# A change to a kernel

A Trainium2 kernel in raw Bass. Each change is traced through the code before it is run; then its result is given, and at the end why.

## The inputs

From the reference program:

~~~python
kernel_name = 'mk_adj_resnorm_d1_adj_r2_b98219'
_drawn_inputs = setup_inputs
def setup_inputs(seed: int=0):
    np.random.seed(seed)
    _w = jnp.asarray
    def _rec_inputs():
        import jax
        import jax.numpy as jnp
        _gk = jax.random.key(seed)
        x = -8.776e-05 + 1 * jax.random.normal(jax.random.fold_in(_gk, 1), (10000, 128), jnp.float32)
        _a = jax.random.bernoulli(jax.random.fold_in(_gk, 2), 0.0016, (10000, 10000))
        _a = jnp.logical_or(_a, jnp.eye(10000, dtype=bool))
        _af = _a.astype(jnp.float32)
        _af = _af * jax.random.uniform(jax.random.fold_in(_gk, 3), (10000, 10000), jnp.float32, 0.05, 1)
        adj = _af
        return (x, adj)
    x, adj = _rec_inputs()
    def _L0_gnn_setup():
        import jax, jax.numpy as jnp
        import numpy as np
        N_USER = 10000
        N_ITEM = 10000
        HID = 128
        key = jax.random.key(seed)
        k1, k2, k3, k4, k5, k6, k7 = jax.random.split(key, 7)
        scale = 1.0 / np.sqrt(HID)
        return {'user_feat': jax.random.normal(k1, (N_USER, HID), dtype=jnp.float32), 'item_feat': jax.random.normal(k2, (N_ITEM, HID), dtype=jnp.float32), 'adj': jax.random.uniform(k3, (N_USER, N_ITEM), dtype=jnp.float32), 'W_item': jax.random.uniform(k4, (HID, HID), dtype=jnp.float32, minval=-scale, maxval=scale), 'b_item': jax.random.uniform(k5, (HID,), dtype=jnp.float32, minval=-scale, maxval=scale), 'W_user': jax.random.uniform(k6, (HID, HID), dtype=jnp.float32, minval=-scale, maxval=scale), 'b_user': jax.random.uniform(k7, (HID,), dtype=jnp.float32, minval=-scale, maxval=scale)}
    _L0_gnn_all = _L0_gnn_setup()
    _L0_gnn_in = {k: v for k, v in _L0_gnn_all.items() if k in ('item_feat', 'W_item', 'b_item', 'W_user', 'b_user')}
    del _L0_gnn_all
    return {'x': x, 'adj': adj, 'L0_gnn_item_feat': _L0_gnn_in['item_feat'], 'L0_gnn_W_item': _L0_gnn_in['W_item'], 'L0_gnn_b_item': _L0_gnn_in['b_item'], 'L0_gnn_W_user': _L0_gnn_in['W_user'], 'L0_gnn_b_user': _L0_gnn_in['b_user']}
def setup_inputs(seed=0):
    import zlib
    import numpy as np
    out = dict(_drawn_inputs(seed))
    spreads = {}
    factors = {}
    for name, (base, spread) in spreads.items():
        noise = np.random.default_rng([zlib.crc32(name.encode()), seed]).standard_normal(out[name].shape)
        drawn = base * np.exp(spread * noise) if base else spread * noise
        out[name] = jnp.asarray(drawn.astype(out[name].dtype))
    for name, factor in factors.items():
        out[name] = (out[name] * factor).astype(out[name].dtype)
    return out
~~~

## The kernel

This version passes the check below. Parts that the changes do not touch are left out, as marked.

~~~python
from contextlib import ExitStack
from dataclasses import dataclass
import concourse.bass as bass
from concourse import mybir
F32 = mybir.dt.float32
F32R = mybir.dt.float32r
ALU = mybir.AluOpType
ACT = mybir.ActivationFunctionType
P = 128
SQ = 32
QUADS = P // SQ
BANDS = 512 // SQ
N_USER = 10000
N_ITEM = 10000
HID = 128
EPS = 1e-5
WIDE = 512
NARROW = N_USER % WIDE
GROUPS = N_USER // WIDE + 1
LOOP_PAIRS = (GROUPS - 4) // 2
BLOCKS = WIDE // P
FULL = N_ITEM // P
TAIL = N_ITEM - FULL * P
USER = FULL
PER_TILE = 4
TILES = (FULL + 2) // PER_TILE
LAST = TILES - 1
LAST_FULL = FULL - LAST * PER_TILE
NARROW_PER_TILE = PER_TILE * WIDE // NARROW
NARROW_TILES = (FULL + 2) // NARROW_PER_TILE + 1
AT_USER, AT_FULL = 1, 2
PACK_HI, PACK_LO, PACK_HI_AGAIN = 0, 32, 64
PACKS = (PACK_HI, PACK_LO, PACK_HI_AGAIN)
HALVES = ((0, 2), (2, PER_TILE))
STEPS = TILES + 1
ADJ_RING = 5
PART_RING = 4
H_PS_RING = 4
WARM = 5
OWN_SLOTS = 6
GUEST_FROM = 3
GUESTS = (ADJ_RING - GUEST_FROM) * PER_TILE
ITEM_SLOTS = OWN_SLOTS + GUESTS
ITEM_LOADS = ((0, 1), (1, 2), (2, 3), (3, 4), (4, 6), (6, 8), (8, 10), (10, 14), (14, 18), (18, 20))
FIRST_ITEMS = (0, P)
ITEM_RANGES = [(max(a * PER_TILE * P, P), min(b * PER_TILE * P, N_ITEM)) for a, b in ITEM_LOADS]
HALVES_BEFORE = 9
HIGH_HALF_AFTER = (11, 13)
LOW_HALF_AFTER = (13, 15)
EARLY_BLOCKS = 16
LATE_BLOCK_AFTER = {3: 16, 5: 17, 7: 18, 9: 19}
TAIL_AFTER_ADD = 16
POOL_LOWS = 9
LOW_BLOCKS_FROM = 4
@dataclass(frozen=True)
class EpilogueAt:
    relu: int
    add_x: int
    turn: int
    sums: int
    gather_sums: int
    total: int
    spread_mean: int
    square: int
    sum_squares: int
    gather_squares: int
    total_squares: int
    std: int
    rstd: int
    spread_rstd: int
BESIDE_WIDE = EpilogueAt(relu=4, add_x=5, turn=6, sums=7, gather_sums=8, total=9, spread_mean=10, square=12,
                         sum_squares=13, gather_squares=14, total_squares=15, std=15, rstd=16, spread_rstd=17)
BESIDE_NARROW = EpilogueAt(relu=4, add_x=5, turn=5, sums=5, gather_sums=6, total=6, spread_mean=7, square=9,
                           sum_squares=9, gather_squares=10, total_squares=10, std=11, rstd=11, spread_rstd=11)
LOAD_X_AT = 10
STORE_AT = 2
def later(g, n):
    return not isinstance(g, int) or g >= n
def narrow(g):
    return isinstance(g, int) and g == GROUPS - 1
def width(g):
    return NARROW if narrow(g) else WIDE
def tiles(g):
    return NARROW_TILES if narrow(g) else TILES
def last(g):
    return tiles(g) - 1
def tile_places(g, t):
    n = NARROW_PER_TILE if narrow(g) else PER_TILE
    return range(n) if t < last(g) else range(AT_FULL, AT_FULL + FULL - last(g) * n)
def epilogue_at(g):
    return BESIDE_NARROW if narrow(g) else BESIDE_WIDE
def tile_of(ring, slot, g):
    u = width(g)
    if u == WIDE:
        return ring[:, slot]
    flat = ring[:, slot].rearrange("p c u -> p (c u)")
    return flat[:, 0:NARROW_PER_TILE * u].rearrange("p (c u) -> p c u", u=u)
def blocks(g):
    return -(-width(g) // P)
def adj_count(g, t):
    return g * 16 * (TILES // ADJ_RING) + 16 * (t // ADJ_RING + 1)
def steps_to(g, t):
    if t < 0:
        return steps_to(g - 1, TILES + t)
    return g * STEPS + t + 2 + (1 if t == last(g) else 0)
def full_chunks(t):
    return PER_TILE if t < LAST else LAST_FULL
def chunk(g, t, c):
    n = NARROW_PER_TILE if narrow(g) else PER_TILE
    if t < last(g):
        return t * n + c
    return USER if c == AT_USER else t * n + c - AT_FULL
def parts(g, t):
    steps = steps_to(g, t)
    if t == last(g):
        return [(range(AT_USER, AT_FULL), steps - 1), (tile_places(g, t), steps)]
    if t == 0 and not later(g, 1):
        return [(range(*HALVES[0]), steps - 1), (range(*HALVES[1]), steps)]
    return [(tile_places(g, t), steps)]
def gnn_kernel(nc, adj_t, adj_tail, x_t, adj_narrow, tail_narrow, x_narrow, item_t, w_item_t, bias_w_user, out, out_last):
    with ExitStack() as ctx:
        def sb(name, shape, dt=F32):
            return ctx.enter_context(nc.sbuf_tensor(name, shape, dt))
        def psum(name, shape):
            return ctx.enter_context(nc.psum_tensor(name, shape, F32))
        def sem(name):
            return ctx.enter_context(nc.semaphore(name))
# ... lines 128 to 130 left out
        tail_in = sb("tail_in", [P, WIDE])
        tail_pack = sb("tail_pack", [P, WIDE], F32R)
        xg = sb("xg", [P, WIDE])
        h_hi = sb("h_hi", [P, USER + 1, HID], F32R)
        with nc.sbuf_tensor("h_full", [P, USER + 1, HID], F32) as h_full:
            pass
        h_lo = sb("h_lo", [P, USER + 1, HID], F32R)
        h_pack = sb("h_pack", [P, HID], F32R)
        h_tail = sb("h_tail", [P, HID])
        items = sb("items", [P, OWN_SLOTS, PER_TILE * P])
        w_item = sb("w_item", [P, HID])
        w_all = sb("w_all", [P, 2 * HID + 1])
        eps = sb("eps", [P, 1])
        ident = sb("ident", [P, P])
        part = sb("part", [P, BANDS])
        gathered = sb("gathered", [SQ, QUADS, BANDS])
        total = sb("total", [SQ, BANDS])
        std_32 = sb("std_32", [SQ, BANDS])
# ... lines 149 to 151 left out
        stats = sb("stats", [P, blocks(GROUPS - 1), 6])
        moments = sb("moments", [P, blocks(GROUPS - 1), 2])
        std = sb("std", [P, blocks(GROUPS - 1)])
        rstd = sb("rstd", [P, blocks(GROUPS - 1)])
        shift = sb("shift", [P, blocks(GROUPS - 1)])
        items_tail = sb("items_tail", [P, P])
        z_t = items[:, 0, :]
        z_b = items[:, 1, :].rearrange("p (n j) -> p n j", j=SQ)
        normed_last = items[:, 1, :].rearrange("p (b n) -> p b n", b=BLOCKS)
        centred = items[:, 2, :].rearrange("p (n j) -> p n j", j=SQ)
        squares = items[:, 3, :].rearrange("p (n j) -> p n j", j=SQ)
        bias_item = w_all[:, 0:HID]
        w_user = w_all[:, HID:2 * HID]
        bias_user = w_all[:, 2 * HID:2 * HID + 1]
        acc = [psum(f"acc{i}", [P, 512]) for i in range(2)]
        z_ps = psum("z_ps", [P, BLOCKS, HID])
        h_ps = [psum(f"h_ps{i}", [P, PER_TILE, HID]) for i in range(H_PS_RING)]
        adj_landed = [sem(f"adj_landed{i}") for i in range(ADJ_RING)]
        half_landed = sem("half_landed")
        item_landed = [sem(f"item_landed{i}") for i in range(len(ITEM_LOADS))]
        items_tail_made = sem("items_tail_made")
        tail_landed = sem("tail_landed")
        x_landed = sem("x_landed")
        w_item_landed = sem("w_item_landed")
        first_items_landed = sem("first_items_landed")
        weights_landed = sem("weights_landed")
        out_stored = sem("out_stored")
# ... lines 179 to 181 left out
        tail_in_zeroed = sem("tail_in_zeroed")
        pads_ready = sem("pads_ready")
        h_product = sem("h_product")
        h_full_made = sem("h_full_made")
# ... lines 186 to 188 left out
        h_lo_made = sem("h_lo_made")
        h_lo_made_dve = sem("h_lo_made_dve")
        h_pack_made = sem("h_pack_made")
        hi_made = sem("hi_made")
        lo_made = sem("lo_made")
        tile_done = sem("tile_done")
        relu_done = sem("relu_done")
        z_added = sem("z_added")
        z_turned = sem("z_turned")
        summed = sem("summed")
        gathered_in = sem("gathered_in")
        totalled = sem("totalled")
        mean_spread = sem("mean_spread")
# ... lines 202 to 210 left out
        shift_done = sem("shift_done")
        out_ready = sem("out_ready")
        def item_tiles(t, cols):
            at = t % ITEM_SLOTS
            if at < OWN_SLOTS:
                return items[:, :, :].rearrange("p s n -> p (s n)")[:, at * PER_TILE * P:at * PER_TILE * P + cols]
            slot, at = divmod(at - OWN_SLOTS, PER_TILE)
            return adj[:, GUEST_FROM + slot].rearrange("p c u -> p (c u)")[:, at * WIDE:at * WIDE + cols]
        def item_load(t):
            return [a <= t < b for a, b in ITEM_LOADS].index(True)
        def item_rows(first, end):
            return item_t[P * first:P * end].rearrange("(p n) -> p n", p=P)
        block = ctx.enter_context(nc.Block())
        @block.sync
        def _(sp):
            def load_items(n):
                a, b = ITEM_LOADS[n]
                if b > ITEM_SLOTS:
                    sp.wait_ge(h_product, b - ITEM_SLOTS)
                first, end = ITEM_RANGES[n]
                skip = first - a * PER_TILE * P
                slots = item_tiles(a, skip + end - first)
                sp.dma_start(slots[:, skip:], item_rows(first, end)).then_inc(item_landed[n], 16)
            def load_adj(g, t):
                if later(g, 1) or t >= ADJ_RING:
                    sp.wait_ge(lo_made, steps_to(g, t - ADJ_RING))
                elif t >= GUEST_FROM:
                    sp.wait_ge(h_product, OWN_SLOTS + (t - GUEST_FROM + 1) * PER_TILE)
                places = tile_places(g, t)
                k = chunk(g, t, places[0])
                u = width(g)
                tail_rows = adj_tail[g] if u == WIDE else tail_narrow
                first, n = P * k * u, len(places)
                rows = (adj_t[g] if u == WIDE else adj_narrow)[first:first + P * n * u]
                if t == last(g):
                    if not later(g, 1):
                        sp.wait_ge(tail_in_zeroed, 1)
                    for at in PACKS:
                        sp.dma_start(tail_in[at:at + TAIL, 0:u], tail_rows).then_inc(tail_landed, 16)
                sp.dma_start(tile_of(adj, t % ADJ_RING, g)[:, places[0]:places[-1] + 1, :],
                             rows.rearrange("(p c u) -> p c u", p=P, u=u)).then_inc(adj_landed[t % ADJ_RING], 16)
            def load_first_half(half):
                a, b = HALVES[half]
                rows = adj_t[0, 0:P * PER_TILE * WIDE].rearrange("(p c u) -> p c u", p=P, u=WIDE)
                sp.dma_start(adj[:, 0, a:b, :], rows[:, a:b, :]).then_inc(adj_landed[0] if half else half_landed, 16)
            def load_x(g):
                if later(g, 1):
                    sp.wait_ge(z_added, g)
                u = width(g)
                sp.dma_start(xg[:, 0:u], x_t[g] if u == WIDE else x_narrow).then_inc(x_landed, 16)
            def store(g):
                sp.wait_ge(out_ready, g + 1)
                if isinstance(g, int) and g == GROUPS - 1:
                    n = blocks(g)
                    sp.dma_start(out_last, normed_last[:, 0:n, :]).then_inc(out_stored, 16)
                else:
                    sp.dma_start(out[g], items[:, 1, :]).then_inc(out_stored, 16)
            def load_group(g):
                for t in range(tiles(g)):
                    if t == STORE_AT and later(g, 2):
                        store(g - 2)
                    if t == LOAD_X_AT:
                        load_x(g)
                    load_adj(g, t)
            sp.dma_start(w_item[:, :], w_item_t).then_inc(w_item_landed, 16)
            for n in range(len(ITEM_LOADS)):
                if n == HALVES_BEFORE:
                    load_first_half(0)
                    load_first_half(1)
                load_items(n)
            for t in range(1, TILES):
                if t == LOAD_X_AT:
                    load_x(0)
                load_adj(0, t)
            load_group(1)
            with sp.Fori(1, LOOP_PAIRS + 1) as i:
                load_group(2 * i)
                load_group(2 * i + 1)
# ... lines 289 to 291 left out
            store(GROUPS - 1)
            sp.wait_ge(out_stored, 16 * GROUPS)
        @block.tensor
        def _(pe):
            def warm_up():
                ones = nc.const_aps.tensor(1.0, [P, P], F32)
                for b in range(WARM):
                    nc.tensor.matmul(z_ps[:, b % BLOCKS, :], ones, ones, start=True, stop=True)
# ... lines 300 to 314 left out
            def tile_product(g, t, parity):
                s = t % PART_RING
                u = width(g)
                into = acc[parity][:, 0:u]
                high, low = tile_of(adj_hi, s, g), tile_of(adj_lo, s, g)
                for places, steps in parts(g, t):
                    pe.wait_ge(hi_made, steps)
                    for c in places:
                        k = chunk(g, t, c)
                        nc.tensor.matmul(into, h_hi[:, k, :], high[:, c, :], start=(k == 0), stop=False)
                        nc.tensor.matmul(into, h_lo[:, k, :], high[:, c, :], start=False, stop=False)
                    pe.wait_ge(lo_made, steps)
                    if t == last(g) and AT_USER in places:
                        nc.tensor.matmul(into, h_pack[:, :], tail_pack[:, 0:u], start=False, stop=False)
                    for c in places:
                        k = chunk(g, t, c)
                        mm = nc.tensor.matmul(into, h_hi[:, k, :], low[:, c, :], start=False, stop=(k == FULL - 1))
                mm.then_inc(tile_done, 1)
            def turn_back(g):
                pe.wait_ge(z_added, g + 1)
                for b in range(blocks(g)):
                    mm = nc.tensor.transpose(z_ps[:, b, :], z_t[:, b * P:b * P + P], ident[:, :])
                mm.then_inc(z_turned, 1)
            def group(g, parity):
                if later(g, 2):
                    pe.wait_ge(relu_done, g - 1)
                for t in range(tiles(g)):
                    tile_product(g, t, parity)
            warm_up()
            pe.wait_ge(w_item_landed, 16)
            for t in range(TILES):
                project_items(t)
            for t in range(TILES):
                if t == LAST:
                    pe.wait_ge(w_lo_made, 1)
                    pe.wait_ge(h_pack_made, 1)
                if t < POOL_LOWS:
                    pe.wait_ge(h_lo_made, t + 1)
                else:
                    pe.wait_ge(h_lo_made_dve, t + 1 - POOL_LOWS)
                tile_product(0, t, 0)
            pe.wait_ge(pads_ready, 1)
            group(1, 1)
            with pe.Fori(1, LOOP_PAIRS + 1) as i:
                group(2 * i, 0)
                group(2 * i + 1, 1)
            group(GROUPS - 2, 0)
            group(GROUPS - 1, 1)
            turn_back(GROUPS - 1)
        @block.scalar
        def _(act):
            def split_hi(g, t):
                a, s = t % ADJ_RING, t % PART_RING
                u = width(g)
                places = tile_places(g, t)
                into, source = tile_of(adj_hi, s, g), tile_of(adj, a, g)
                if later(g, 1) or t >= PART_RING:
                    act.wait_ge(tile_done, g * TILES + t - PART_RING + 1)
                if t == last(g):
                    act.wait_ge(tail_landed, 16 * len(PACKS) * (g + 1))
                    nc.scalar.copy(tail_pack[:, 0:u], tail_in[:, 0:u])
                    act.wait_ge(x_landed, 16 * (g + 1))
                    nc.scalar.copy(into[:, AT_USER, :], xg[:, 0:u]).then_inc(hi_made, 1)
                act.wait_ge(adj_landed[a], adj_count(g, t))
                nc.scalar.copy(into[:, places[0]:places[-1] + 1, :],
                               source[:, places[0]:places[-1] + 1, :]).then_inc(hi_made, 1)
            def split_hi_half(half):
                a, b = HALVES[half]
                act.wait_ge(adj_landed[0] if half else half_landed, 16)
                nc.scalar.copy(adj_hi[:, 0, a:b, :], adj[:, 0, a:b, :]).then_inc(hi_made, 1)
            def split_h(t):
                n = full_chunks(t)
                act.wait_ge(h_full_made, t + 1)
                if t == LAST:
                    nc.scalar.copy(h_pack[:, :], h_tail[:, :])
                k = t * PER_TILE
                nc.scalar.copy(h_hi[:, k:k + n, :], h_full[:, k:k + n, :]).then_inc(h_hi_made, 1)
            def relu(g, parity):
                act.wait_ge(tile_done, g * TILES + tiles(g))
                if later(g, 1):
                    act.wait_ge(z_turned, g)
                u = width(g)
                nc.scalar.activation(z_t[:, 0:u], acc[parity][:, 0:u], ACT.Relu,
                                     bias=bias_user).then_inc(relu_done, 1)
            def gather(n):
                act.wait_ge(summed, n)
                if later(n, 2):
                    act.wait_ge(totalled, n - 1)
                for q in range(QUADS):
                    ins = nc.scalar.copy(gathered[:, q, :], part[q * SQ:q * SQ + SQ, :])
                ins.then_inc(gathered_in, 1)
            def spread_mean(g):
                act.wait_ge(totalled, 2 * g + 1)
                if later(g, 1):
                    act.wait_ge(centred_made, g)
                for q in range(QUADS):
                    ins = nc.scalar.mul(minus_mean[q * SQ:q * SQ + SQ, :], total[:, :], -1.0 / HID)
                ins.then_inc(mean_spread, 1)
            def square(g):
                act.wait_ge(centred_made, g + 1)
                if later(g, 1):
                    act.wait_ge(summed, 2 * g)
                nc.scalar.activation(squares, centred, ACT.Square).then_inc(squared, 1)
            def deviation_32(g):
                act.wait_ge(totalled, 2 * g + 2)
                if later(g, 1):
                    act.wait_ge(rstd_32_done, g)
                nc.scalar.activation(std_32[:, :], total[:, :], ACT.Sqrt, bias=eps[0:SQ, 0:1],
                                     scale=1.0 / HID).then_inc(std_32_done, 1)
            def spread_rstd(g):
                act.wait_ge(rstd_32_done, g + 1)
                if later(g, 1):
                    act.wait_ge(out_ready, g)
                for q in range(QUADS):
                    ins = nc.scalar.copy(rstd_all[q * SQ:q * SQ + SQ, :], rstd_32[:, :])
                ins.then_inc(rstd_spread, 1)
            def deviation_last():
                act.wait_ge(moments_done, 1)
                nc.scalar.activation(std[:, :], moments[:, :, 1], ACT.Sqrt, bias=eps[:, 0:1]).then_inc(std_done, 1)
            def normalise_last(g):
                act.wait_ge(shift_done, 1)
                act.wait_ge(out_stored, 16 * g)
                for b in range(blocks(g)):
                    ins = nc.scalar.activation(normed_last[:, b, :], z_ps[:, b, :], ACT.Identity,
                                               bias=shift[:, b:b + 1], scale=rstd[:, b:b + 1])
                ins.then_inc(out_ready, 1)
            def group(g, parity):
                at = epilogue_at(g)
                for t in range(tiles(g)):
                    split_hi(g, t)
                    if t == at.relu:
                        relu(g - 1, 1 - parity)
                    if t == at.gather_sums:
                        gather(2 * (g - 1) + 1)
                    if t == at.spread_mean:
                        spread_mean(g - 1)
                    if t == at.square:
                        square(g - 1)
                    if t == at.gather_squares:
                        gather(2 * (g - 1) + 2)
                    if t == at.std:
                        deviation_32(g - 1)
                    if t == at.spread_rstd:
                        spread_rstd(g - 1)
            act.dma_start(item_tiles(0, P), item_rows(*FIRST_ITEMS)).then_inc(first_items_landed, 16)
            act.dma_start(w_all[:, :], bias_w_user).then_inc(weights_landed, 16)
            for t in range(EARLY_BLOCKS):
                split_h(t)
                if t in HIGH_HALF_AFTER:
                    split_hi_half(HIGH_HALF_AFTER.index(t))
            for t in range(1, TILES):
                if t == LAST:
                    act.wait_ge(weights_landed, 16)
                    nc.scalar.copy(h_hi[:, USER, :], w_user).then_inc(w_hi_made, 1)
                split_hi(0, t)
                if t in LATE_BLOCK_AFTER:
                    split_h(LATE_BLOCK_AFTER[t])
            act.wait_ge(pads_ready, 1)
            group(1, 1)
            with act.Fori(1, LOOP_PAIRS + 1) as i:
                group(2 * i, 0)
                group(2 * i + 1, 1)
            group(GROUPS - 2, 0)
            group(GROUPS - 1, 1)
            relu(GROUPS - 1, 1)
            deviation_last()
            normalise_last(GROUPS - 1)
        @block.gpsimd
        def _(pool):
            nc.gpsimd.memset(ident[:, :], 0.0).then_inc(ident_zeroed, 1)
            pool.wait_ge(ident_zeroed, 1)
            nc.gpsimd.affine_select(out=ident[:, :], in_=ident[:, :], compare_op=ALU.not_equal, fill=1.0,
                                    base=0, pattern=[[-1, P]], channel_multiplier=1).then_inc(ident_ready, 1)
            nc.gpsimd.memset(items_tail[:, :], 0.0).then_inc(items_tail_zeroed, 1)
            for t in range(POOL_LOWS):
                n = full_chunks(t)
                k = t * PER_TILE
                pool.wait_ge(h_hi_made, t + 1)
                nc.gpsimd.tensor_tensor(h_lo[:, k:k + n, :], h_full[:, k:k + n, :],
                                        h_hi[:, k:k + n, :].bitcast(F32), ALU.subtract).then_inc(h_lo_made, 1)
            again = slice(PACK_HI_AGAIN, PACK_HI_AGAIN + TAIL)
            pool.wait_ge(h_lo_made, POOL_LOWS)
            pool.wait_ge(h_hi_made, TILES)
            nc.gpsimd.tensor_tensor(h_pack[again, :], h_tail[again, :],
                                    h_pack[again, :].bitcast(F32), ALU.subtract).then_inc(h_pack_made, 1)
            pool.wait_ge(h_pack_made, 1)
            pool.wait_ge(w_hi_made, 1)
            nc.gpsimd.tensor_tensor(h_lo[:, USER, :], w_user, h_hi[:, USER, :].bitcast(F32),
                                    ALU.subtract).then_inc(w_lo_made, 1)
            def centre_and_scale(g):
                pool.wait_ge(z_turned, g + 1)
                pool.wait_ge(mean_spread, g + 1)
                if later(g, 1):
                    pool.wait_ge(out_ready, g)
                nc.gpsimd.tensor_tensor(centred, z_b, minus_mean[:, :, None].to_broadcast([P, BANDS, SQ]),
                                        ALU.add).then_inc(centred_made, 1)
                pool.wait_ge(centred_made, g + 1)
                pool.wait_ge(rstd_spread, g + 1)
                nc.gpsimd.tensor_tensor(z_b, centred, rstd_all[:, :, None].to_broadcast([P, BANDS, SQ]),
                                        ALU.mult).then_inc(out_ready, 1)
            centre_and_scale(0)
            with pool.Fori(1, LOOP_PAIRS + 1) as i:
                centre_and_scale(2 * i - 1)
                centre_and_scale(2 * i)
            centre_and_scale(GROUPS - 3)
            centre_and_scale(GROUPS - 2)
        @block.vector
        def _(dve):
            def add_item_bias(t):
                n = full_chunks(t)
                k = t * PER_TILE
                dve.wait_ge(h_product, t + 1)
                if t == LAST:
                    nc.vector.tensor_tensor(h_tail[:, :], h_ps[t % H_PS_RING][:, n, :], bias_item, ALU.add)
                nc.vector.tensor_tensor(h_full[:, k:k + n, :], h_ps[t % H_PS_RING][:, 0:n, :],
                                        bias_item[:, None, :].to_broadcast([P, n, HID]),
                                        ALU.add).then_inc(h_full_made, 1)
            def copy_items_tail():
                dve.wait_ge(items_tail_zeroed, 1)
                dve.wait_ge(item_landed[item_load(LAST)], 16)
                cols = (FULL - LAST * PER_TILE) * P
                landed = item_tiles(LAST, cols + TAIL)[:, cols:cols + TAIL]
                packs = items_tail[:, 0:len(PACKS) * PACK_LO].rearrange("p (n c) -> p n c", c=PACK_LO)[:, :, 0:TAIL]
                nc.vector.tensor_copy(packs, landed[:, None, :].to_broadcast([P, len(PACKS), TAIL])).then_inc(
                    items_tail_made, 1)
            def split_h_lo(t):
                n = full_chunks(t)
                k = t * PER_TILE
                dve.wait_ge(h_hi_made, t + 1)
                nc.vector.tensor_tensor(h_lo[:, k:k + n, :], h_full[:, k:k + n, :],
                                        h_hi[:, k:k + n, :].bitcast(F32), ALU.subtract).then_inc(h_lo_made_dve, 1)
            def split_lo(g, t):
                a, s = t % ADJ_RING, t % PART_RING
                u = width(g)
                places = tile_places(g, t)
                into, high, source = tile_of(adj_lo, s, g), tile_of(adj_hi, s, g), tile_of(adj, a, g)
                if t == last(g):
                    low = slice(PACK_LO, PACK_LO + TAIL)
                    dve.wait_ge(hi_made, steps_to(g, t) - 1)
                    nc.vector.tensor_tensor(tail_pack[low, 0:u], tail_in[low, 0:u],
                                            tail_pack[low, 0:u].bitcast(F32), ALU.subtract)
                    nc.vector.tensor_tensor(into[:, AT_USER, :], xg[:, 0:u], high[:, AT_USER, :].bitcast(F32),
                                            ALU.subtract).then_inc(lo_made, 1)
                dve.wait_ge(hi_made, steps_to(g, t))
                nc.vector.tensor_tensor(into[:, places[0]:places[-1] + 1, :], source[:, places[0]:places[-1] + 1, :],
                                        high[:, places[0]:places[-1] + 1, :].bitcast(F32),
                                        ALU.subtract).then_inc(lo_made, 1)
            def split_lo_half(half):
                a, b = HALVES[half]
                dve.wait_ge(hi_made, half + 1)
                nc.vector.tensor_tensor(adj_lo[:, 0, a:b, :], adj[:, 0, a:b, :],
                                        adj_hi[:, 0, a:b, :].bitcast(F32), ALU.subtract).then_inc(lo_made, 1)
            def add_x(g):
                dve.wait_ge(relu_done, g + 1)
                u = width(g)
                nc.vector.tensor_tensor(z_t[:, 0:u], z_t[:, 0:u], xg[:, 0:u], ALU.add).then_inc(z_added, 1)
            def turn(g):
                dve.wait_ge(z_added, g + 1)
                if later(g, 1):
                    dve.wait_ge(out_stored, 16 * g)
                nc.vector.transpose(items[:, 1, :], z_t).then_inc(z_turned, 1)
            def sum_bands(g):
                dve.wait_ge(z_turned, g + 1)
                if later(g, 1):
                    dve.wait_ge(gathered_in, 2 * g)
                nc.vector.tensor_reduce(part[:, :], z_b, mybir.AxisListType.X, ALU.add).then_inc(summed, 1)
            def sum_square_bands(g):
                dve.wait_ge(squared, g + 1)
                dve.wait_ge(gathered_in, 2 * g + 1)
                nc.vector.tensor_reduce(part[:, :], squares, mybir.AxisListType.X, ALU.add).then_inc(summed, 1)
            def total_sums(g):
                dve.wait_ge(gathered_in, 2 * g + 1)
                if later(g, 1):
                    dve.wait_ge(std_32_done, g)
                nc.vector.tensor_reduce(total[:, :], gathered[:, :, :].rearrange("p q n -> p n q"),
                                        mybir.AxisListType.X, ALU.add).then_inc(totalled, 1)
            def total_squares(g):
                dve.wait_ge(gathered_in, 2 * g + 2)
                dve.wait_ge(mean_spread, g + 1)
                nc.vector.tensor_reduce(total[:, :], gathered[:, :, :].rearrange("p q n -> p n q"),
                                        mybir.AxisListType.X, ALU.add).then_inc(totalled, 1)
            def reciprocal_32(g):
                dve.wait_ge(std_32_done, g + 1)
                if later(g, 1):
                    dve.wait_ge(rstd_spread, g)
                nc.vector.reciprocal(rstd_32[:, :], std_32[:, :]).then_inc(rstd_32_done, 1)
            def statistics_last(g):
                dve.wait_ge(z_turned, g + 1)
                for b in range(blocks(g)):
                    ins = nc.vector.bn_stats(stats[:, b, :], z_ps[:, b, :])
                ins.then_inc(stats_done, 1)
            def aggregate_last(g):
                dve.wait_ge(stats_done, 1)
                dve.nop(nofuse=True)
                for b in range(blocks(g)):
                    ins = nc.vector.bn_aggr(moments[:, b, :], stats[:, b, :])
                ins.then_inc(moments_done, 1)
            def reciprocal_last():
                dve.wait_ge(std_done, 1)
                nc.vector.reciprocal(rstd[:, :], std[:, :]).then_inc(rstd_done, 1)
            def mean_shift_last():
                dve.wait_ge(rstd_done, 1)
                nc.vector.scalar_tensor_tensor(out=shift[:, :], in0=moments[:, :, 0], scalar=-1.0,
                                               in1=rstd[:, :], op0=ALU.mult, op1=ALU.mult).then_inc(shift_done, 1)
            def group(g):
                at = epilogue_at(g)
                for t in range(tiles(g)):
                    split_lo(g, t)
                    if t == at.add_x:
                        add_x(g - 1)
                    if t == at.turn:
                        turn(g - 1)
                    if t == at.sums:
                        sum_bands(g - 1)
                    if t == at.total:
                        total_sums(g - 1)
                    if t == at.sum_squares:
                        sum_square_bands(g - 1)
                    if t == at.total_squares:
                        total_squares(g - 1)
                    if t == at.rstd:
                        reciprocal_32(g - 1)
            nc.vector.memset(tail_in[:, :], 0.0).then_inc(tail_in_zeroed, 1)
            nc.vector.memset(eps[:, :], EPS).then_inc(pads_ready, 1)
            dve.wait_ge(weights_landed, 16)
            for t in range(TILES):
                add_item_bias(t)
                if t == TAIL_AFTER_ADD:
                    copy_items_tail()
                if t in LOW_HALF_AFTER:
                    split_lo_half(LOW_HALF_AFTER.index(t))
            for t in range(1, TILES):
                split_lo(0, t)
                if t >= LOW_BLOCKS_FROM and POOL_LOWS + t - LOW_BLOCKS_FROM < TILES:
                    split_h_lo(POOL_LOWS + t - LOW_BLOCKS_FROM)
            group(1)
            with dve.Fori(1, LOOP_PAIRS + 1) as i:
                group(2 * i)
                group(2 * i + 1)
            group(GROUPS - 2)
            group(GROUPS - 1)
            add_x(GROUPS - 1)
            statistics_last(GROUPS - 1)
            aggregate_last(GROUPS - 1)
            reciprocal_last()
            mean_shift_last()
def kernel(x, adj, L0_gnn_item_feat, L0_gnn_W_item, L0_gnn_b_item, L0_gnn_W_user, L0_gnn_b_user):
    import numpy as np
    import concourse.bacc as bacc
    from concourse.bass_utils import run_bass_kernel_spmd
    full = FULL * P
    wide = N_USER - NARROW
    adj, x = np.asarray(adj), np.asarray(x)
    def in_tiles(chunks, per_tile):
        return np.concatenate([chunks[:, :, c:c + per_tile].reshape(len(chunks), -1)
                               for c in range(0, FULL, per_tile)], axis=1)
    items = np.asarray(L0_gnn_item_feat).T
    groups = adj[:wide].reshape(GROUPS - 1, WIDE, N_ITEM)
    arrays = {
        "adj_t": in_tiles(groups[:, :, :full].reshape(GROUPS - 1, WIDE, FULL, P).transpose(0, 3, 2, 1), PER_TILE),
        "adj_tail": np.ascontiguousarray(groups[:, :, full:].transpose(0, 2, 1)),
        "x_t": np.ascontiguousarray(x[:wide].reshape(GROUPS - 1, WIDE, HID).transpose(0, 2, 1)),
        "adj_narrow": in_tiles(adj[wide:, :full].reshape(1, NARROW, FULL, P).transpose(0, 3, 2, 1), NARROW_PER_TILE)[0],
        "tail_narrow": np.ascontiguousarray(adj[wide:, full:].T),
        "x_narrow": np.ascontiguousarray(x[wide:].T),
        "item_t": np.concatenate([items[:, a:b].ravel() for a, b in [FIRST_ITEMS, *ITEM_RANGES]]),
        "w_item_t": np.ascontiguousarray(np.asarray(L0_gnn_W_item).T),
        "bias_w_user": np.concatenate([np.broadcast_to(np.asarray(L0_gnn_b_item), (P, HID)),
                                       np.asarray(L0_gnn_W_user).T, np.asarray(L0_gnn_b_user)[:, None]], axis=1),
    }
    nc = bacc.Bacc("TRN2", target_bir_lowering=False, num_devices=1)
    args = [nc.dram_tensor(n, v.shape, mybir.dt.from_np(v.dtype), kind="ExternalInput").ap() for n, v in arrays.items()]
    out = nc.dram_tensor("out", (GROUPS - 1, P, WIDE), F32, kind="ExternalOutput").ap()
    out_last = nc.dram_tensor("out_last", (P, blocks(GROUPS - 1), HID), F32, kind="ExternalOutput").ap()
    gnn_kernel(nc, *args, out, out_last)
    r = run_bass_kernel_spmd(nc, [arrays], core_ids=[0])
    got = r.results[0]["out"].reshape(GROUPS - 1, QUADS, SQ, BANDS, SQ).transpose(0, 3, 2, 1, 4)
    last = r.results[0]["out_last"].transpose(1, 0, 2).reshape(-1, HID)[:NARROW]
    return np.concatenate([got.reshape(wide, HID), last])
~~~

## The check

Each version is built for the chip and then run in the instruction-level simulator with its race detector on. The run must end, and the outputs must be finite and agree with the reference within bounds. A version can fail by a data race, a semaphore race, a deadlock, NaN or inf, wrong values, a read of memory that it has not written, or a refusal by the build. The simulator fills memory that was never written with NaN and refuses most reads of bytes that still belong to an earlier tile. The race detector takes semaphore waits and drains, with what follows from them, as order. Queue order serves between TensorE's matmuls and transposes, except in the row-tile case below; on another engine it does not order a compute instruction's write after an earlier compute instruction's read, whatever the distance. It also counts as data races, when nothing orders them, two engines on one PSUM bank and 32-partition quadrant, reads included; two matmuls from different row tiles of one tiling mode into one bank and quadrant; and two Pool instructions in which different Q7 cores both read or both write the same 16 partitions, the cores being counted from each operand's start partition. A wait on an engine's compute instruction covers its earlier compute instructions. Most reads of SBUF or PSUM bytes last written under another tensor's name are refused, padding included.

## Change 1, to the kernel above

~~~diff
--- before.py
+++ after.py
@@ -54,8 +54,7 @@
 LOW_BLOCKS_FROM = 4
 @dataclass(frozen=True)
 class EpilogueAt:
-    relu: int
-    add_x: int
+    finish: int
     turn: int
     sums: int
     gather_sums: int
@@ -68,12 +67,18 @@
     std: int
     rstd: int
     spread_rstd: int
-BESIDE_WIDE = EpilogueAt(relu=4, add_x=5, turn=6, sums=7, gather_sums=8, total=9, spread_mean=10, square=12,
+BESIDE_WIDE = EpilogueAt(finish=4, turn=6, sums=7, gather_sums=8, total=9, spread_mean=10, square=12,
                          sum_squares=13, gather_squares=14, total_squares=15, std=15, rstd=16, spread_rstd=17)
-BESIDE_NARROW = EpilogueAt(relu=4, add_x=5, turn=5, sums=5, gather_sums=6, total=6, spread_mean=7, square=9,
+BESIDE_NARROW = EpilogueAt(finish=4, turn=5, sums=5, gather_sums=6, total=6, spread_mean=7, square=9,
                            sum_squares=9, gather_squares=10, total_squares=10, std=11, rstd=11, spread_rstd=11)
 LOAD_X_AT = 10
 STORE_AT = 2
+PIECES = ((0, P), (P, NARROW))
+PIECE_BLOCKS = ((0,), (1, 2))
+BIAS_ROW = TAIL
+PACKED_ROWS = TAIL + 1
+BIAS_ROWS = (PACK_HI + BIAS_ROW, PACK_HI_AGAIN + BIAS_ROW)
+BIAS_BEFORE = 6
 def later(g, n):
     return not isinstance(g, int) or g >= n
 def narrow(g):
@@ -117,7 +122,7 @@
     if t == 0 and not later(g, 1):
         return [(range(*HALVES[0]), steps - 1), (range(*HALVES[1]), steps)]
     return [(tile_places(g, t), steps)]
-def gnn_kernel(nc, adj_t, adj_tail, x_t, adj_narrow, tail_narrow, x_narrow, item_t, w_item_t, bias_w_user, out, out_last):
+def gnn_kernel(nc, adj_t, adj_tail, x_t, adj_narrow, tail_narrow, x_narrow, item_t, w_item_t, bias_w_user, b_user, out, out_last):
     with ExitStack() as ctx:
         def sb(name, shape, dt=F32):
             return ctx.enter_context(nc.sbuf_tensor(name, shape, dt))
@@ -139,7 +144,7 @@
         h_tail = sb("h_tail", [P, HID])
         items = sb("items", [P, OWN_SLOTS, PER_TILE * P])
         w_item = sb("w_item", [P, HID])
-        w_all = sb("w_all", [P, 2 * HID + 1])
+        w_all = sb("w_all", [P, 2 * HID])
         eps = sb("eps", [P, 1])
         ident = sb("ident", [P, P])
         part = sb("part", [P, BANDS])
@@ -157,15 +162,15 @@
         items_tail = sb("items_tail", [P, P])
         z_t = items[:, 0, :]
         z_b = items[:, 1, :].rearrange("p (n j) -> p n j", j=SQ)
-        normed_last = items[:, 1, :].rearrange("p (b n) -> p b n", b=BLOCKS)
+        normed_last = items[:, 4, :].rearrange("p (b n) -> p b n", b=BLOCKS)
         centred = items[:, 2, :].rearrange("p (n j) -> p n j", j=SQ)
         squares = items[:, 3, :].rearrange("p (n j) -> p n j", j=SQ)
         bias_item = w_all[:, 0:HID]
         w_user = w_all[:, HID:2 * HID]
-        bias_user = w_all[:, 2 * HID:2 * HID + 1]
         acc = [psum(f"acc{i}", [P, 512]) for i in range(2)]
         z_ps = psum("z_ps", [P, BLOCKS, HID])
         h_ps = [psum(f"h_ps{i}", [P, PER_TILE, HID]) for i in range(H_PS_RING)]
+        last_ps = [z_ps[:, 0, :], h_ps[0][:, 0, :], h_ps[1][:, 0, :]]
         adj_landed = [sem(f"adj_landed{i}") for i in range(ADJ_RING)]
         half_landed = sem("half_landed")
         item_landed = [sem(f"item_landed{i}") for i in range(len(ITEM_LOADS))]
@@ -192,7 +197,12 @@
         hi_made = sem("hi_made")
         lo_made = sem("lo_made")
         tile_done = sem("tile_done")
-        relu_done = sem("relu_done")
+        ones_made = sem("ones_made")
+        ones_landed = sem("ones_landed")
+        b_user_landed = sem("b_user_landed")
+        piece_done = sem("piece_done")
+        block_turned = sem("block_turned")
+        rest_ready = sem("rest_ready")
         z_added = sem("z_added")
         z_turned = sem("z_turned")
         summed = sem("summed")
@@ -256,11 +266,23 @@
             def load_x(g):
                 if later(g, 1):
                     sp.wait_ge(z_added, g)
+                else:
+                    sp.wait_ge(ones_landed, 16 * len(BIAS_ROWS))
                 u = width(g)
                 sp.dma_start(xg[:, 0:u], x_t[g] if u == WIDE else x_narrow).then_inc(x_landed, 16)
+            def load_ones():
+                sp.wait_ge(tail_in_zeroed, 1)
+                sp.wait_ge(ones_made, 1)
+                for row in BIAS_ROWS:
+                    sp.dma_start(tail_in[row:row + 1, :], xg[0:1, :]).then_inc(ones_landed, 16)
+            def load_b_user():
+                sp.wait_ge(h_full_made, TILES)
+                for row in BIAS_ROWS:
+                    sp.dma_start(h_tail[row:row + 1, :], b_user).then_inc(b_user_landed, 16)
             def store(g):
                 sp.wait_ge(out_ready, g + 1)
                 if isinstance(g, int) and g == GROUPS - 1:
+                    sp.wait_ge(rest_ready, 1)
                     n = blocks(g)
                     sp.dma_start(out_last, normed_last[:, 0:n, :]).then_inc(out_stored, 16)
                 else:
@@ -279,6 +301,9 @@
                     load_first_half(1)
                 load_items(n)
             for t in range(1, TILES):
+                if t == BIAS_BEFORE:
+                    load_ones()
+                    load_b_user()
                 if t == LOAD_X_AT:
                     load_x(0)
                 load_adj(0, t)
@@ -330,14 +355,14 @@
                         k = chunk(g, t, c)
                         mm = nc.tensor.matmul(into, h_hi[:, k, :], low[:, c, :], start=False, stop=(k == FULL - 1))
                 mm.then_inc(tile_done, 1)
-            def turn_back(g):
-                pe.wait_ge(z_added, g + 1)
-                for b in range(blocks(g)):
-                    mm = nc.tensor.transpose(z_ps[:, b, :], z_t[:, b * P:b * P + P], ident[:, :])
-                mm.then_inc(z_turned, 1)
+            def turn_back():
+                for p, bs in enumerate(PIECE_BLOCKS):
+                    pe.wait_ge(piece_done, p + 1)
+                    for b in bs:
+                        nc.tensor.transpose(last_ps[b], z_t[:, b * P:b * P + P], ident[:, :]).then_inc(block_turned, 1)
             def group(g, parity):
                 if later(g, 2):
-                    pe.wait_ge(relu_done, g - 1)
+                    pe.wait_ge(z_added, g - 1)
                 for t in range(tiles(g)):
                     tile_product(g, t, parity)
             warm_up()
@@ -360,7 +385,7 @@
                 group(2 * i + 1, 1)
             group(GROUPS - 2, 0)
             group(GROUPS - 1, 1)
-            turn_back(GROUPS - 1)
+            turn_back()
         @block.scalar
         def _(act):
             def split_hi(g, t):
@@ -386,16 +411,10 @@
                 n = full_chunks(t)
                 act.wait_ge(h_full_made, t + 1)
                 if t == LAST:
+                    act.wait_ge(b_user_landed, 16 * len(BIAS_ROWS))
                     nc.scalar.copy(h_pack[:, :], h_tail[:, :])
                 k = t * PER_TILE
                 nc.scalar.copy(h_hi[:, k:k + n, :], h_full[:, k:k + n, :]).then_inc(h_hi_made, 1)
-            def relu(g, parity):
-                act.wait_ge(tile_done, g * TILES + tiles(g))
-                if later(g, 1):
-                    act.wait_ge(z_turned, g)
-                u = width(g)
-                nc.scalar.activation(z_t[:, 0:u], acc[parity][:, 0:u], ACT.Relu,
-                                     bias=bias_user).then_inc(relu_done, 1)
             def gather(n):
                 act.wait_ge(summed, n)
                 if later(n, 2):
@@ -431,19 +450,14 @@
             def deviation_last():
                 act.wait_ge(moments_done, 1)
                 nc.scalar.activation(std[:, :], moments[:, :, 1], ACT.Sqrt, bias=eps[:, 0:1]).then_inc(std_done, 1)
-            def normalise_last(g):
+            def normalise_last():
                 act.wait_ge(shift_done, 1)
-                act.wait_ge(out_stored, 16 * g)
-                for b in range(blocks(g)):
-                    ins = nc.scalar.activation(normed_last[:, b, :], z_ps[:, b, :], ACT.Identity,
-                                               bias=shift[:, b:b + 1], scale=rstd[:, b:b + 1])
-                ins.then_inc(out_ready, 1)
-            def group(g, parity):
+                nc.scalar.activation(normed_last[:, 0, :], last_ps[0], ACT.Identity,
+                                     bias=shift[:, 0:1], scale=rstd[:, 0:1]).then_inc(out_ready, 1)
+            def group(g):
                 at = epilogue_at(g)
                 for t in range(tiles(g)):
                     split_hi(g, t)
-                    if t == at.relu:
-                        relu(g - 1, 1 - parity)
                     if t == at.gather_sums:
                         gather(2 * (g - 1) + 1)
                     if t == at.spread_mean:
@@ -470,15 +484,14 @@
                 if t in LATE_BLOCK_AFTER:
                     split_h(LATE_BLOCK_AFTER[t])
             act.wait_ge(pads_ready, 1)
-            group(1, 1)
+            group(1)
             with act.Fori(1, LOOP_PAIRS + 1) as i:
-                group(2 * i, 0)
-                group(2 * i + 1, 1)
-            group(GROUPS - 2, 0)
-            group(GROUPS - 1, 1)
-            relu(GROUPS - 1, 1)
+                group(2 * i)
+                group(2 * i + 1)
+            group(GROUPS - 2)
+            group(GROUPS - 1)
             deviation_last()
-            normalise_last(GROUPS - 1)
+            normalise_last()
         @block.gpsimd
         def _(pool):
             nc.gpsimd.memset(ident[:, :], 0.0).then_inc(ident_zeroed, 1)
@@ -492,7 +505,7 @@
                 pool.wait_ge(h_hi_made, t + 1)
                 nc.gpsimd.tensor_tensor(h_lo[:, k:k + n, :], h_full[:, k:k + n, :],
                                         h_hi[:, k:k + n, :].bitcast(F32), ALU.subtract).then_inc(h_lo_made, 1)
-            again = slice(PACK_HI_AGAIN, PACK_HI_AGAIN + TAIL)
+            again = slice(PACK_HI_AGAIN, PACK_HI_AGAIN + PACKED_ROWS)
             pool.wait_ge(h_lo_made, POOL_LOWS)
             pool.wait_ge(h_hi_made, TILES)
             nc.gpsimd.tensor_tensor(h_pack[again, :], h_tail[again, :],
@@ -564,10 +577,18 @@
                 dve.wait_ge(hi_made, half + 1)
                 nc.vector.tensor_tensor(adj_lo[:, 0, a:b, :], adj[:, 0, a:b, :],
                                         adj_hi[:, 0, a:b, :].bitcast(F32), ALU.subtract).then_inc(lo_made, 1)
-            def add_x(g):
-                dve.wait_ge(relu_done, g + 1)
-                u = width(g)
-                nc.vector.tensor_tensor(z_t[:, 0:u], z_t[:, 0:u], xg[:, 0:u], ALU.add).then_inc(z_added, 1)
+            def relu_and_add_x(g, parity):
+                dve.wait_ge(tile_done, g * TILES + tiles(g))
+                if later(g, 1):
+                    dve.wait_ge(z_turned, g)
+                nc.vector.scalar_tensor_tensor(out=z_t, in0=acc[parity][:, :], scalar=0.0, in1=xg[:, :],
+                                               op0=ALU.max, op1=ALU.add).then_inc(z_added, 1)
+            def finish_pieces(g, parity):
+                dve.wait_ge(tile_done, g * TILES + tiles(g))
+                dve.wait_ge(z_turned, g)
+                for a, b in PIECES:
+                    nc.vector.scalar_tensor_tensor(out=z_t[:, a:b], in0=acc[parity][:, a:b], scalar=0.0, in1=xg[:, a:b],
+                                                   op0=ALU.max, op1=ALU.add).then_inc(piece_done, 1)
             def turn(g):
                 dve.wait_ge(z_added, g + 1)
                 if later(g, 1):
@@ -599,9 +620,9 @@
                     dve.wait_ge(rstd_spread, g)
                 nc.vector.reciprocal(rstd_32[:, :], std_32[:, :]).then_inc(rstd_32_done, 1)
             def statistics_last(g):
-                dve.wait_ge(z_turned, g + 1)
                 for b in range(blocks(g)):
-                    ins = nc.vector.bn_stats(stats[:, b, :], z_ps[:, b, :])
+                    dve.wait_ge(block_turned, b + 1)
+                    ins = nc.vector.bn_stats(stats[:, b, :], last_ps[b])
                 ins.then_inc(stats_done, 1)
             def aggregate_last(g):
                 dve.wait_ge(stats_done, 1)
@@ -614,14 +635,19 @@
                 nc.vector.reciprocal(rstd[:, :], std[:, :]).then_inc(rstd_done, 1)
             def mean_shift_last():
                 dve.wait_ge(rstd_done, 1)
-                nc.vector.scalar_tensor_tensor(out=shift[:, :], in0=moments[:, :, 0], scalar=-1.0,
-                                               in1=rstd[:, :], op0=ALU.mult, op1=ALU.mult).then_inc(shift_done, 1)
-            def group(g):
+                nc.vector.scalar_tensor_tensor(out=shift[:, 0:1], in0=moments[:, 0, 0:1], scalar=-1.0,
+                                               in1=rstd[:, 0:1], op0=ALU.mult, op1=ALU.mult).then_inc(shift_done, 1)
+            def normalise_rest(g):
+                for b in range(1, blocks(g)):
+                    ins = nc.vector.tensor_scalar(normed_last[:, b, :], last_ps[b], moments[:, b, 0:1],
+                                                  rstd[:, b:b + 1], ALU.subtract, ALU.mult)
+                ins.then_inc(rest_ready, 1)
+            def group(g, parity):
                 at = epilogue_at(g)
                 for t in range(tiles(g)):
                     split_lo(g, t)
-                    if t == at.add_x:
-                        add_x(g - 1)
+                    if t == at.finish:
+                        relu_and_add_x(g - 1, 1 - parity)
                     if t == at.turn:
                         turn(g - 1)
                     if t == at.sums:
@@ -635,6 +661,7 @@
                     if t == at.rstd:
                         reciprocal_32(g - 1)
             nc.vector.memset(tail_in[:, :], 0.0).then_inc(tail_in_zeroed, 1)
+            nc.vector.memset(xg[0:1, :], 1.0).then_inc(ones_made, 1)
             nc.vector.memset(eps[:, :], EPS).then_inc(pads_ready, 1)
             dve.wait_ge(weights_landed, 16)
             for t in range(TILES):
@@ -647,17 +674,18 @@
                 split_lo(0, t)
                 if t >= LOW_BLOCKS_FROM and POOL_LOWS + t - LOW_BLOCKS_FROM < TILES:
                     split_h_lo(POOL_LOWS + t - LOW_BLOCKS_FROM)
-            group(1)
+            group(1, 1)
             with dve.Fori(1, LOOP_PAIRS + 1) as i:
-                group(2 * i)
-                group(2 * i + 1)
-            group(GROUPS - 2)
-            group(GROUPS - 1)
-            add_x(GROUPS - 1)
+                group(2 * i, 0)
+                group(2 * i + 1, 1)
+            group(GROUPS - 2, 0)
+            group(GROUPS - 1, 1)
+            finish_pieces(GROUPS - 1, 1)
             statistics_last(GROUPS - 1)
             aggregate_last(GROUPS - 1)
             reciprocal_last()
             mean_shift_last()
+            normalise_rest(GROUPS - 1)
 def kernel(x, adj, L0_gnn_item_feat, L0_gnn_W_item, L0_gnn_b_item, L0_gnn_W_user, L0_gnn_b_user):
     import numpy as np
     import concourse.bacc as bacc
@@ -680,7 +708,8 @@
         "item_t": np.concatenate([items[:, a:b].ravel() for a, b in [FIRST_ITEMS, *ITEM_RANGES]]),
         "w_item_t": np.ascontiguousarray(np.asarray(L0_gnn_W_item).T),
         "bias_w_user": np.concatenate([np.broadcast_to(np.asarray(L0_gnn_b_item), (P, HID)),
-                                       np.asarray(L0_gnn_W_user).T, np.asarray(L0_gnn_b_user)[:, None]], axis=1),
+                                       np.asarray(L0_gnn_W_user).T], axis=1),
+        "b_user": np.ascontiguousarray(np.asarray(L0_gnn_b_user)[None, :]),
     }
     nc = bacc.Bacc("TRN2", target_bir_lowering=False, num_devices=1)
     args = [nc.dram_tensor(n, v.shape, mybir.dt.from_np(v.dtype), kind="ExternalInput").ap() for n, v in arrays.items()]
~~~

### Trace

1. Hunks in order.
- `EpilogueAt`: `relu`, `add_x` become `finish=4`; new constants `PIECES`, `BIAS_ROWS`, `BIAS_BEFORE`.
- `w_all` loses a column; `normed_last` moves from `items` slot 1 to slot 4; `last_ps` names z_ps, h_ps[0], h_ps[1].
- Semaphores: `relu_done` goes; `ones_made`, `ones_landed`, `b_user_landed`, `piece_done`, `block_turned`, `rest_ready` come.
- SP: `load_ones`, `load_b_user`, new waits in `load_x` and `store`.
- PE: `turn_back` by pieces; acc reuse waits on `z_added`.
- ACT: relu removed; `split_h(LAST)` waits for the bias; `normalise_last` does block 0 only and loses a wait.
- Pool: `again` grows to 17 rows.
- DVE: `relu_and_add_x`, `finish_pieces`, per-block statistics, `normalise_rest`, a memset of `xg[0:1]`.
- Host: `b_user` array of shape (1, 128).

2. Bias rows. TAIL = 10000 - 78·128 = 16, so BIAS_ROWS = 16 and 80. The tail DMAs write rows 0–15, 32–47, 64–79, so rows 16 and 80 keep their ones across groups. h_pack row 16 becomes rounded b_user; Pool's `again` = 64..80 makes row 80 the remainder. Row 48 of tail_in stays zero. The single packed matmul therefore adds b_user once, high plus low. The max against 0 then follows the bias, and x is added after it: the arithmetic is the same as before.

3. Are the ones written before they are read? `load_ones` waits for `tail_in_zeroed` and `ones_made`. `load_x(0)` waits for `ones_landed` 32 before it overwrites xg. The tail load at t=19 is issued after that wait on SP, so ACT's `tail_landed` 48 carries the order to the `tail_pack` copy. Closed.

4. Is h_tail ordered? DVE writes h_tail ahead of the h_full instruction that makes `h_full_made` 20; SP waits for 20, then writes rows 16 and 80; ACT waits for `b_user_landed` 32 before `nc.scalar.copy(h_pack[:, :], h_tail[:, :])`. Pool waits for `h_hi_made` 20, which follows that copy, and PE waits for `h_pack_made`. Closed.

5. Can SP's wait for `h_full_made` 20, before adjacency tile 6, lock up? The item loads and tiles 1–5 are already issued. DVE's twenty additions need h_product, the weights and, at t=13 and 15, hi_made 1 and 2 from the first-half copies, whose loads precede the last item load. Tile 5's wait for lo_made 2 is met after t=15. ACT's late block 19 comes after split_hi(0, 9), and tiles 6–9 are issued after the bias load, which needs nothing from ACT's block 19. `project_items` is partly left out; the printed lines show no cycle.

6. DVE takes relu's place. In group 1 at t=4 it runs g=0 on acc[0], waiting for tile_done 20. A middle trip, group 2i: g=2i-1, acc[1], tile_done (2i-1)·20+20, `z_turned` 2i-1. The last wide one: g=18, acc[0], tile_done 380. PE's group g waits for `z_added` g-1, meaning groups up to g-2 have left acc. DVE reads the other acc bank while PE writes. xg was waited for by ACT before the hi_made that DVE awaits, and `load_x(g)` awaits `z_added` g. One PSUM input and one SBUF input are legal. Closed.

7. ACT's removed relu carried a `tile_done` wait. Does ACT still follow PE's reads of `items` slot 3 before writing `squares`? split_hi's `tile_done` wait in group 1 covers all earlier PE work. Pool's slot 2 write follows z_turned, which follows tile_done. Both hold.

8. The end, g=19: width 272, 12 narrow tiles, three blocks. `finish_pieces` waits for tile_done 392 and z_turned 19, the count of wide turns 0..18. piece_done 1 releases block 0, 2 releases blocks 1 and 2. Block 2 reads z_t[:, 256:384]; columns past 272 hold group 18's values, which are finite and whose output rows are dropped by `[:NARROW]`. The transposes go to three banks, so bn_stats on z_ps does not meet the write into h_ps[0], a PSUM collision by the Trainium skill's PSUM page if it did. Later ACT reads z_ps while DVE reads h_ps[0] and h_ps[1]: distinct banks again.

9. `normalise_rest` reads rstd, after the `rstd_done` wait in `mean_shift_last`, and moments, ordered through moments_done and std_done. (x - mean)·rstd is correct. Slot 4's old item readers on PE precede tile_done. `store(19)` waits for `out_ready` 20 and `rest_ready` 1, so it needs both writers.

10. The removed line `act.wait_ge(out_stored, 16 * g)` protected slot 1, and slot 4 no longer needs that. Did it order anything else? `out_ready` has two incrementers: Pool's multiply, once for each group 0..18, and ACT's `normalise_last`, once. With the old wait, out_stored 304 meant that store(18) had finished, so Pool's nineteenth increment and SP's wait for 19 came before ACT's.

11. Is that order recovered elsewhere? In group 19, ACT's `spread_rstd(18)` at t=11 waits, of `out_ready`, only for 18 and then releases Pool through `rstd_spread` 19. Pool's multiply over [P, 512] then runs. Meanwhile ACT goes to `deviation_last`, which awaits moments_done, and then to shift_done. Behind those stand DVE's `finish_pieces` (tile_done, z_turned), PE's block_turned and DVE's own chain. None of them waits for Pool's multiply 18: DVE's last `out_stored` wait is turn(18)'s 16·18, which covers groups 0..17. The increments are concurrent.

12. `store(g)` waits `sp.wait_ge(out_ready, g + 1)`. For g=18 that is 19. Pool's 18 earlier increments plus ACT's one also make 19, so ACT's increment can release a DMA of `items[:, 1, :]` while Pool still writes z_b. The call store(18) lies in left-out lines 289–291; the final wait for 16 · GROUPS stores and load_group's stores of g-2, which reach 17, require it. On likely timing Pool arrives first, so the values may be right, but no semaphore guarantees it.

13. Weighing: the bias path, acc reuse, banks and the last pieces close. The one fault is certain in the ordering graph whatever the schedule: two unordered increments can meet the wait for 19. A data race on slot 1 follows from the same gap, but the direct statement is the semaphore race. The forecast is that the race detector reports `out_ready`.

Verdict before the run: it fails with a semaphore race (chance of passing: 6 in 100).

### Result

The version failed with a semaphore race.

~~~text
SemaphoreRace: Activation (I-3240) increments semaphore 161:out_ready from 19 to 20 and is not ordered after SP (I-619)'s wait for it >= 19, which can be met by Pool (I-3319) (incremented it to 19) and also by this update: on hardware the wait may pass after either.
~~~

## Trying a fix

Steps 10 to 12 found this fault: Activation's I-3240 in `normalise_last` raises `out_ready` from 19 to 20, unordered against Pool's I-3319 and SP's wait for 19. ACT must follow Pool's nineteenth increment; waiting on `out_ready` itself does that without restoring the store wait.

~~~diff
--- before.py
+++ after.py
@@ -453,4 +453,5 @@
             def normalise_last():
                 act.wait_ge(shift_done, 1)
+                act.wait_ge(out_ready, GROUPS - 1)
                 nc.scalar.activation(normed_last[:, 0, :], last_ps[0], ACT.Identity,
                                      bias=shift[:, 0:1], scale=rstd[:, 0:1]).then_inc(out_ready, 1)
~~~

Before ACT's increment only Pool raises `out_ready`, so a wait for 19 needs all of its multiplies. ACT's increment then follows every increment that SP's wait counted. Pool's last multiply needs `rstd_spread` 19, which ACT issues earlier in group 19, so no cycle forms. The remaining risk is a second fault, hidden so far, in the bias rows or the last pieces; the trace found those closed. Chance of passing: 90 in 100.

The patched version passed the check.

The run confirms that the added wait closes the semaphore race and that the check finds no second fault; the patched version was not run on a chip. The patch cures the fault. It gives up one overlap: ACT's normalisation of block 0 can no longer run before Pool's last multiply. Raising `rest_ready` from ACT as well, in place of `out_ready`, with `store(19)` waiting for 2 there and for 19 on `out_ready`, would avoid that by the code; it was not run.

## Why change 1 failed

The message rests on this rule for a wait for at least a count: an increment that a wait does not count, but that can stand in for one that it counted, must be ordered after that wait, or after the increments that it counted. In the passing kernel `act.wait_ge(out_stored, 16 * g)` with g = 19 demanded 304, all nineteen wide stores, so Activation's increment came after SP's wait.

By the code, a chip that ran Activation first could store `items[:, 1, :]` while Pool still writes `z_b`. Timing probably favours Pool, but nothing enforces it; not run.

The trace in hindsight. The forecast was right. Steps 10 to 12 decided it. Recounted: 16 · 19 = 304, 16 · 18 = 288, 19 · 20 + 12 = 392, and `load_group` stores up to 17.

The call of `store(18)` rested on left-out lines; the message's SP wait for `>= 19` settles that it is there. The pass of the patched version agrees with the closing of the bias rows, banks and piecewise finish in simulation. The slot 1 data race named in step 13 was not reported; the patched version does not have it, since Activation raises `out_ready` only after Pool's nineteenth increment.

To carry over. When a wait is removed, because a buffer moved or for any other reason, check whether it also ordered increments of a semaphore that two engines raise, and add up whether the late engine's increment can stand in for the other's at an earlier wait.
